# A change to a kernel

A Trainium2 kernel in raw Bass. Each change is traced through the code before it is run; then its result is given, and at the end why.

## The inputs

The reference program's inputs, by name, type and shape:

~~~text
L0_attn_x: float32 [8, 512, 128]
L0_attn_alpha: float32 []
L0_attn_Wq: float32 [128, 128]
L0_attn_bq: float32 [128]
L0_attn_Wk: float32 [128, 128]
L0_attn_bk: float32 [128]
L0_attn_Wv: float32 [128, 128]
L0_attn_bv: float32 [128]
L0_attn_W_o: float32 [16, 8, 8]
L0_attn_Wfc: float32 [128, 128]
L0_attn_bfc: float32 [128]
L0_ffn_router_w: float32 [8, 128]
L0_ffn_expert_bias: float32 [8]
L0_ffn_w1: float32 [8, 256, 128]
L0_ffn_w3: float32 [8, 256, 128]
L0_ffn_w2: float32 [8, 128, 256]
L0_ffn_sw1: float32 [2, 256, 128]
L0_ffn_sw3: float32 [2, 256, 128]
L0_ffn_sw2: float32 [2, 128, 256]
L1_attn_Wq: float32 [128, 128]
L1_attn_Wk: float32 [128, 128]
L1_attn_Wv: float32 [128, 128]
L1_attn_Wo: float32 [128, 128]
L1_ffn_w_g: float32 [8, 128]
L1_ffn_c_fc: float32 [8, 128, 512]
L1_ffn_c_proj: float32 [8, 512, 128]
~~~

## The kernel

This version passes the check below. Parts that the changes do not touch are left out, as marked.

~~~python
from contextlib import ExitStack
import concourse.bass as bass
from concourse import mybir
ALU = mybir.AluOpType
ACT = mybir.ActivationFunctionType
AX = mybir.AxisListType
F32 = mybir.dt.float32
F32R = mybir.dt.float32r
BF16 = mybir.dt.bfloat16
I32 = mybir.dt.int32
P = 128
B, S, D = 8, 512, 128
TOK = B * S
TPC = S // P
TILES = TOK // P
H, HD = 16, 8
# ... lines 17 to 29 left out
def macaron(nc, x, alpha, w_qkv0, bias_rows0, wo0, wo0_t, wfc0, router0, expert_bias, up0, down0,
            w_qkv1, wo1, router1, up1, down1, out, stop_after=99):
    ctx = ExitStack()
    with ctx:
# ... lines 34 to 37 left out
        ps = ctx.enter_context(nc.psum_tensor("ps", [P, 8, 512], F32))
        X = sb("X", [P, TILES, D])
        XT = sb("XT", [P, TOK])
        dn1 = sb("dn1", [P, U1, HB1, D])
        ident = sb("ident", [P, P])
        ident_b = sb("ident_b", [P, P], BF16)
        before = sb("before", [P, P], BF16)
# ... lines 45 to 58 left out
        xn = sb("xn", [P, TPC, D])
# ... lines 60 to 74 left out
        for n in names:
            kinds = ["tr_done", "xt_copied", "lg_done", "lg_copied", "var_ready", "rstd_ready", "xn_ready"]
            if n == "F1b":
                kinds = []
            if n in ("P", "F0a", "F1a"):
                kinds = [k for k in kinds if k != "lg_copied" and (k != "lg_done" or n == "P")]
            if n == "P":
                kinds.append("split_done")
            if n[0] == "F":
                kinds += ["split_done", "up_done", "pre_done", "hi_done", "lo_done", "down_done", "y_copied", "y_back", "x_added"]
                kinds += ["prod_done", "weighed"] if n[1] == "0" else ["sq_done", "lo_pool"]
# ... lines 86 to 92 stand in the diff
                          "t_ready", "y_exp", "pvh_done"]
            sems[n] = {k: sem(f"{n}_{k}") for k in kinds}
        ENGINES = 4
        LAG, RING, SLOTS = (4, 5), (5, 8), (4, 8)
        PART = 4
        AT = ({"y_copy": 4, "turn_back": 6, "add": 7, "root": 8, "apply": 9, "turn": 11, "copy": 12, "score": 14},
              {"y_copy": 5, "turn_back": 8, "add": 9, "root": 11, "apply": 13, "turn": 16, "copy": 18, "score": 20})
# ... lines 100 to 104 left out
        def norm_stats_vector(eng, s, i, c):
# ... lines 106 to 112 left out
            eng.tensor_scalar(var_eps[:, :], mv[:, :, 1], EPS, None, ALU.add).then_inc(s["var_ready"], 1)
# ... lines 114 to 120 left out
        def norm_logits_vector(eng, s, i, c, lay, bank=7):
            eng.wait_ge(s["lg_done"], i + 1)
            lg = ps[:, bank, 0:TPC * E].rearrange("p (t e) -> p t e", e=E)
            dst = logits[:, bass.ds(TPC * c, TPC), :]
            eng.tensor_tensor(dst, lg, ebias[:, lay, :].unsqueeze(1).to_broadcast([P, TPC, E]),
                              ALU.add).then_inc(s["lg_copied"], 1)
# ... lines 127 to 129 left out
        def norm_turn_tensor(eng, s, i, bank=6):
# ... lines 131 to 135 left out
        def norm_logits_tensor(eng, s, i, lay, bank=7, copies=1):
# ... lines 137 to 142 left out
        def norm_scalar(eng, s, i, c, lay, bank=6):
# ... lines 144 to 146 left out
            eng.activation(xT_c[:, :], ps[:, bank, :], ACT.Copy).then_inc(s["xt_copied"], 1)
            eng.activation(XT[:, bass.ds(c * S, S)], ps[:, bank, :], ACT.Copy).then_inc(s["xt_copied"], 1)
# ... lines 149 to 174 left out
        def all_chunks(eng, chunk):
            chunk(0, 0, 0)
            chunk(1, 1, 1)
            with eng.Fori(1, B // 2) as k:
                chunk(2 * k, 0, 2)
                chunk(2 * k + 1, 1, 2)
# ... lines 181 to 186 left out
        def ffn_tensor(eng, s, lay, XS, hl, yT, w_hi, w_lo, dn_hi, dn_lo, nxt, number):
# ... lines 188 to 206 left out
            def down(c, p, done, j):
# ... lines 208 to 215 left out
                if j == 0 and done == 0:
                    eng.wait_ge(dn_split, number + 1)
# ... lines 218 to 228 left out
            def chunk(c, p, done):
                for j in range(N):
                    up(c, p, done, j)
                    if j >= lag:
                        down(c, p, done, j - lag)
                    elif done:
                        down(c - 1, 1 - p, done - 1, N - lag + j)
                    if done:
                        if j == at["turn_back"]:
                            turn_back(c, 1 - p)
                        if nxt != "end" and j == at["turn"]:
                            norm_turn_tensor(eng, s, c - 1)
                        if nxt in (0, 1) and j == at["score"]:
                            norm_logits_tensor(eng, s, c - 1, nxt)
# ... lines 243 to 248 left out
        def copy_y_scalar(eng, s, N, yT, c, p):
            eng.wait_ge(s["down_done"], c * N)
            eng.wait_ge(s["y_back"], c)
            eng.activation(yT[:, :], ps[:, 4 + p, :], ACT.Copy).then_inc(s["y_copied"], 1)
        def gated_scalar(eng, s, h, hl, yT, nxt):
# ... lines 254 to 257 left out
            def top(c, done, j):
# ... lines 259 to 265 left out
                eng.activation(hl[:, 0, j % slots, :], h[:, j % ring, :], ACT.Copy).then_inc(s["hi_done"], 1)
            def chunk(c, p, done):
                for j in range(N):
                    n = c * N + j
                    eng.wait_ge(s["up_done"], n + 1)
                    if done * N + j >= ring:
                        eng.wait_ge(s["lo_done"], n - ring + 1)
                    eng.activation(h[:, j % ring, :], ps[:, (j * G) % 4, :], ACT.Silu).then_inc(s["pre_done"], 1)
                    if j >= 2:
                        top(c, done, j - 2)
                    elif done:
                        top(c - 1, done - 1, N + j - 2)
                    if done:
                        if j == at["y_copy"]:
                            copy_y_scalar(eng, s, N, yT, c, 1 - p)
                        if nxt != "end" and j == at["copy"]:
                            norm_scalar(eng, s, c - 1, c - 1, nxt)
# ... lines 283 to 288 left out
        def squared_scalar(eng, s, h, hl, yT, nxt):
# ... lines 290 to 293 left out
            def chunk(c, p, done):
                for j in range(N):
                    n = c * N + j
                    z = h[:, j % ring, :]
                    eng.wait_ge(s["pre_done"], n + 1)
                    eng.activation(z, z, ACT.Square).then_inc(s["sq_done"], 1)
                    if not on_pool(j):
                        if done * N + j >= slots:
                            eng.wait_ge(s["down_done"], n - slots + 1)
                        eng.wait_ge(s["sq_done"], n + 1)
                        eng.activation(hl[:, 0, j % slots, :], z, ACT.Copy).then_inc(s["hi_done"], 1)
                    if done:
                        if j == at["y_copy"]:
                            copy_y_scalar(eng, s, N, yT, c, 1 - p)
                        if nxt != "end" and j == at["copy"]:
                            norm_scalar(eng, s, c - 1, c - 1, nxt)
# ... lines 310 to 313 left out
        def add_y_vector(eng, s, c, p):
            eng.wait_ge(s["y_back"], c + 1)
            x_c = tiles_of(c - 1)
            eng.tensor_tensor(x_c, x_c, ps[:, 4 + p, :].rearrange("p (t d) -> p t d", d=D), ALU.add).then_inc(s["x_added"], 1)
# ... lines 318 to 326 left out
        def gated_vector(eng, s, h, hl, nxt):
# ... lines 328 to 335 left out
            def chunk(c, p, done):
                for j in range(N):
                    z = h[:, j % ring, :]
                    eng.wait_ge(s["pre_done"], c * N + j + 1)
                    eng.tensor_tensor(z, z, ps[:, (j * G + 1) % 4, :], ALU.mult).then_inc(s["prod_done"], 1)
                    if j >= 2:
                        rest(c, j - 2)
                    elif done:
                        rest(c - 1, N + j - 2)
                    if done:
                        between_vector(eng, s, c, p, j, at, nxt)
# ... lines 347 to 352 left out
        def squared_vector(eng, s, h, hl, cwb, loads, nxt):
# ... lines 354 to 361 left out
            def chunk(c, p, done):
# ... lines 363 to 388 left out
        def gated_gpsimd(eng, s, XS, h, cwb, loads, nxt):
            U, HB, G = ffn_shape(0)
            N, ring, at = U * HB, RING[0], AT[0]
            def chunk(c, p, done):
                eng.wait_ge(s["up_done"], c * N if done else 1)
                split_gpsimd(eng, s, XS, (c + 1) % B, 1 - p)
                for j in range(NSH * HB, N):
                    r = j - NSH * HB
                    z = h[:, j % ring, :]
                    if r % (E * HB // 2) == 0:
                        eng.wait_ge(weights_in[2 * r // (E * HB)], 16 * (loads + c + 1))
                    eng.wait_ge(s["prod_done"], c * N + j + 1)
                    eng.tensor_tensor(z, z, cwb[:, r // HB, :], ALU.mult).then_inc(s["weighed"], 1)
                    if done and nxt != "end" and j == at["root"]:
                        norm_gpsimd(eng, s, c - 1)
# ... lines 404 to 406 left out
        def squared_gpsimd(eng, s, XS, h, hl, nxt):
            U, HB, G = ffn_shape(1)
            N, slots, ring, at = U * HB, SLOTS[1], RING[1], AT[1]
            def chunk(c, p, done):
                eng.wait_ge(s["up_done"], c * N if done else 1)
                split_gpsimd(eng, s, XS, (c + 1) % B, 1 - p)
                for j in range(N):
                    if not on_pool(j):
                        continue
                    n = c * N + j
                    z, hi, lo = h[:, j % ring, :], hl[:, 0, j % slots, :], hl[:, 1, j % slots, :]
                    if done * N + j >= slots:
                        eng.wait_ge(s["down_done"], n - slots + 1)
                    eng.wait_ge(s["sq_done"], n + 1)
                    gate_gpsimd(eng)
                    eng.tensor_copy(hi, z)
                    eng.drain()
                    eng.tensor_tensor(lo, z, hi.bitcast(F32), ALU.subtract).then_inc(s["lo_pool"], 1)
                    if done and nxt != "end" and j == at["root"]:
                        norm_gpsimd(eng, s, c - 1)
# ... lines 427 to 429 left out
        def gate_gpsimd(eng):
            eng.tensor_tensor(gated[:, :], half_neg[:, 0:1], half_neg[:, 0:1], ALU.mult)
            eng.drain()
# ... lines 433 to 531 left out
        def route_buffers(scratch, oh_b):
            taken = [0]
# ... lines 534 to 557 left out
        def tail_steps(s, lay, rows_of, on, oT, rden, bank=OUT):
# ... lines 559 to 564 left out
            def divide_vector(eng, n, t):
# ... lines 566 to 569 left out
                eng.tensor_tensor(on[:, t, :].rearrange("p (h d) -> p h d", d=HD), v[:, :, 0:HD],
                                  rden.unsqueeze(2).to_broadcast([P, H, HD]), ALU.mult).then_inc(s["on_ready"], 1)
# ... lines 572 to 576 left out
            def copy_back_scalar(eng, n):
                eng.wait_ge(s["oT_tr"], n)
                eng.activation(oT[:, :], ps[:, bank, :], ACT.Copy).then_inc(s["oT_ready"], 1)
# ... lines 580 to 585 left out
            def residual_vector(eng, n, chunk):
                eng.wait_ge(s["o_done"], n)
                x_c = tiles_of(chunk)
                eng.tensor_tensor(x_c, x_c, ps[:, bank, :].rearrange("p (t d) -> p t d", d=D),
                                  ALU.add).then_inc(s["x_added"], 1)
# ... lines 591 to 599 left out
        with ExitStack() as st:
# ... lines 601 to 609 left out
            def body(block):
                s = sems["P"]
                @block.sync
                def _(eng):
                    eng.dma_start(X[:, :, :], x).then_inc(load["x"], 16)
                    for dst, src in ((rw[0], router0), (rw[1], router1), (wfc, wfc0), (qkv_w[0], w_qkv0),
                                     (qkv_w[1], w_qkv1), (out_w[1], wo1)):
                        eng.dma_start(dst[:, :], src).then_inc(load["small"], 16)
                    eng.dma_start(ebias[:, 0, :], expert_bias.to_broadcast([P, E])).then_inc(load["small"], 16)
                    eng.dma_start(alpha_s[:, :], alpha.to_broadcast([P, 1])).then_inc(load["small"], 16)
                    for n, dst in enumerate((bq_s, bk, bv, bfc)):
                        eng.dma_start(dst[:, :], bias_rows0[n:n + 1, :].to_broadcast([P, D])).then_inc(load["small"], 16)
                    eng.wait_ge(consts_ready, 1)
                    for h in range(H):
                        eng.dma_start(wo_t[h * HD:(h + 1) * HD, h * HD:(h + 1) * HD], wo0_t[h]).then_inc(load["small"], 16)
                    eng.dma_start(stage[:, :], up0).then_inc(load["up0"], 16)
                    eng.dma_start(dn0[:, :, :, :], down0).then_inc(load["rest"], 16)
                @block.gpsimd
                def _(eng):
# ... lines 629 to 652 left out
                def _(eng):
# ... lines 654 to 673 left out
                def _(eng):
                    for c in range(B):
                        eng.wait_ge(s["tr_done"], c + 1)
                        eng.activation(XT[:, c * S:(c + 1) * S], ps[:, c % 6, :], ACT.Copy).then_inc(s["xt_copied"], 1)
                    eng.wait_ge(load["up0"], 16)
                    eng.activation(up0_hi[:, :, :].rearrange("p u n -> p (u n)"), stage[:, :],
                                   ACT.Copy).then_inc(s["split_done"], 1)
                    eng.wait_ge(step, 1)
                    eng.activation(out_w[0][:, :], ps[:, 6, 0:D], ACT.Copy)
                    barrier(eng, 0)
                @block.vector
                def _(eng):
                    eng.wait_ge(load["x"], 16)
                    for c in range(B):
# ... lines 688 to 694 left out
                        eng.tensor_scalar(var_0[:, tiles[0]:tiles[0] + TPC], mv_0[:, tiles[0]:tiles[0] + TPC, 1], EPS,
                                          None, ALU.add).then_inc(s["var_ready"], 1)
# ... lines 697 to 715 left out
        def ffn_phase(name, lay, nxt):
# ... lines 717 to 721 left out
            number = ["F0a", "F0b", "F1a", "F1b"].index(name)
# ... lines 723 to 725 left out
            with ExitStack() as st:
# ... lines 727 to 742 left out
                def body(block):
# ... lines 744 to 746 left out
                    def _(eng):
                        if lay == 1:
                            eng.wait_ge(bar, ENGINES * b0)
                            eng.dma_start(w_raw, up1).then_inc(load["up1"], 16)
                            eng.dma_start(dn1[:, :, :, :], down1).then_inc(load["dn1"], 16)
                        weights_sync(eng, s, lay, cw_t, cwb, m0 + 3, number)
                    @block.tensor
                    def _(eng):
                        route_tensor(eng, buf, n0, lay)
                        turn_weights_tensor(eng, m0)
                        if lay == 1:
                            eng.wait_ge(up1_split, load_number)
                        ffn_tensor(eng, s, lay, XS, hl, yT, w_hi, w_lo, dn_hi, dn_lo, nxt, number)
                        barrier(eng, b0)
                    @block.scalar
                    def _(eng):
                        eng.preload_act_table(ACT.Exp)
                        eng.activation(XS[:, 0, 0, :], XT[:, 0:S], ACT.Copy).then_inc(xs_top, 1)
                        if lay == 0:
                            eng.activation(dn_hi[:, :, :, :], dn_raw[:, :, :, :], ACT.Copy).then_inc(dn_top, 1)
                        route_scalar(eng, buf, n0)
                        if lay == 1:
                            eng.preload_act_table(ACT.Sqrt)
                            eng.wait_ge(load["up1"], 16 * load_number)
                            eng.activation(w_top, w_raw, ACT.Copy).then_inc(up1_top, 1)
                            eng.wait_ge(load["dn1"], 16 * load_number)
                            eng.activation(dn_hi[:, :, :, :], dn_raw[:, :, :, :], ACT.Copy).then_inc(dn_top, 1)
# ... lines 774 to 782 left out
                    def _(eng):
                        route_vector(eng, buf, n0, lay, load_number)
                        eng.wait_ge(xs_top, number + 1)
                        eng.tensor_tensor(XS[:, 0, 1, :], XT[:, 0:S], XS[:, 0, 0, :].bitcast(F32),
                                          ALU.subtract).then_inc(s["split_done"], 1)
                        if lay == 1:
                            eng.wait_ge(up1_top, load_number)
                            eng.tensor_tensor(w_rest, w_raw, w_top.bitcast(F32), ALU.subtract).then_inc(up1_split, 1)
                        eng.wait_ge(dn_top, number + 1)
                        eng.tensor_tensor(dn_lo[:, :, :, :], dn_raw[:, :, :, :], dn_hi[:, :, :, :].bitcast(F32),
                                          ALU.subtract).then_inc(dn_split, 1)
                        if lay == 0:
                            gated_vector(eng, s, h, hl, nxt)
                        else:
                            squared_vector(eng, s, h, hl, cwb, B * number, nxt)
                        barrier(eng, b0)
                    @block.gpsimd
                    def _(eng):
                        if lay == 1:
                            flags = buf[9][:, 0, :]
                            eng.memset(flags, 1.0)
                            eng.drain()
                            eng.memset(flags.rearrange("p (e n) -> p e n", e=E)[:, :, 0:1], 0.0)
                            eng.drain().then_inc(restart_ready, 1)
                        if lay == 0:
                            gated_gpsimd(eng, s, XS, h, cwb, B * number, nxt)
                        else:
                            squared_gpsimd(eng, s, XS, h, hl, nxt)
                        barrier(eng, b0)
# ... lines 812 to 815 left out
        def attn0():
            name, lay, nxt = "A0", 0, 0
            UNITS = 4 * TPC
            HALVES = 2 * UNITS
            TURNED = 3 * TPC
            BEHIND, LAST = 8, 10
            TURN, OUT0, SPARE = 3, 6, 7
# ... lines 823 to 826 left out
            with ExitStack() as st:
                def ab(n, shape, dt=F32):
                    return sb(f"{name}_{n}", shape, dt, st)
# ... lines 830 to 833 left out
                KT = ab("KT", [P, 4, S], F32R)
                KZ = ab("KZ", [P, 2, 4, S], F32R)
                QZ = ab("QZ", [P, 2, 4, S], F32R)
                OT = ab("OT", [P, 4, S])
                rden = ab("rden", [P, H])
                on, oT = xn, xT_c
                PT = dn1[:, :, :, :].rearrange("p u b d -> p (u b d)").rearrange("p (n k b q) -> p n k b q", n=4, k=2, b=2)
                xa = ab("xa", [P, S])
                qs = ab("qs", [P, 2, TPC, D])
                v_new = ab("v_new", [P, TPC, D])
                (turn_out, divide, turn_back, copy_back, project_out, residual) = tail_steps(
                    s, lay, lambda t, g: OT[:, g, t * P:(t + 1) * P], on, oT, rden[:, :], SPARE)
# ... lines 846 to 854 stand in the diff
                    return h % 3
                def two(bank, w0, w1):
                    return ps[:, bank, :].rearrange("p (b w) -> p b w", b=2)[:, :, w0:w1]
                def group_turn(n):
                    return (n // 4) * 3 + n % 4
                def body(block):
                    @block.gpsimd
                    def _(eng):
                        eng.iota(dist_i, pattern=[[1, WIN]], base=-HALO, channel_multiplier=-1)
# ... lines 864 to 870 stand in the diff
                        eng.memset(KA[:, :, :, 3 * HD:3 * HD + 1].bitcast(F32), 1.0)
                        eng.drain().then_inc(pad_ready, 1)
                        def three(a, k):
                            return a[:, :, :, k * HD:(k + 1) * HD].rearrange("p t h r -> p (t h) r")
                        def rows_q(k, p):
                            q3 = qs[:, 0].rearrange("p t (h d) -> p (t h) d", d=HD)
                            qa = QA[:, p]
                            gate_gpsimd(eng)
# ... lines 879 to 882 left out
                            eng.drain().then_inc(s["asm_done"], 1)
                        def rows_k(k):
                            k3 = qs[:, 1].rearrange("p t (h d) -> p (t h) d", d=HD)
                            gate_gpsimd(eng)
                            eng.tensor_copy(three(KA, 0), k3)
                            eng.tensor_copy(three(KA, 2), k3)
# ... lines 889 to 901 stand in the diff
                            eng.tensor_tensor(VA[:, m, :, 0:HD], v_new[:, m, :].rearrange("p (h d) -> p h d", d=HD),
                                              bv[:, :].rearrange("p (h d) -> p h d", d=HD),
                                              ALU.add).then_inc(s["va_ready"], 1)
                        eng.wait_ge(s["qs_ready"], 1)
# ... lines 906 to 919 stand in the diff
                            eng.wait_ge(s["qk_tr"], turned + 3)
# ... lines 921 to 935 stand in the diff
                        eng.preload_act_table(ACT.Exp)
                        eng.activation(col[:, 17:18], alpha_s[:, :], ACT.Exp, scale=-1.0).then_inc(step, 1)
                        eng.wait_ge(step, n0 + 3)
                        eng.activation(col[:, 22:23], ps[:, 0, 0:1], ACT.Exp, scale=-1.0).then_inc(step, 1)
                        def input_scalar(chunk):
                            eng.activation(xa[:, :], XT[:, bass.ds(chunk * S, S)], ACT.Copy).then_inc(s["xs_ready"], 1)
                        def take_v(k):
                            eng.wait_ge(s["pj_done"], 3 * (k + 1))
                            if not (isinstance(k, int) and k == 0):
                                eng.wait_ge(s["va_ready"], TPC * k)
                            eng.activation(v_new[:, :, :].rearrange("p t d -> p (t d)"), ps[:, SPARE, :],
                                           ACT.Copy).then_inc(s["v_taken"], 1)
# ... lines 948 to 959 stand in the diff
                            for i in range(2):
                                eng.wait_ge(s["s2_done"], 2 * n + i + 1)
                                if not (isinstance(n, int) and n < 4):
                                    eng.wait_ge(s["pv_done"], n - 3)
                                eng.activation(PT[:, m, i, :, w0:w1], two(4 + i, w0, w1),
                                               ACT.Exp).then_inc(s["exp_done"], 1)
                        def copy_out(c, g):
                            eng.wait_ge(s["pv_done"], UNITS * c + 4 * g + 4)
                            eng.wait_ge(s["on_tr"], TPC * (c + 1))
                            eng.activation(OT[:, g, :], ps[:, OUT0, :], ACT.Copy).then_inc(s["ot_copied"], 1)
# ... lines 970 to 972 left out
                        def chunk(c, p, done):
                            first = done == 0
                            for n in range(UNITS):
                                if n % 4 == (LAST + 3) % 4:
# ... lines 977 to 979 left out
                                    elif not first:
                                        copy_out(c - 1, (v + UNITS) // 4)
                                g = n // 4
                                number = 2 + TURNED * c + group_turn(n)
                                if n % 4 == 0:
                                    take_turned(number, KT[:, (g + 1) % 4, :])
                                if n % 4 == 1:
                                    take_turned(number, QT[:, (g + 1) % 2, :])
                                if n % 4 == 2:
                                    if first and g == 0:
# ... lines 990 to 996 stand in the diff
                                elif not first:
                                    weights(c - 1, u + UNITS)
                                if n == 1:
                                    take_v(c)
                                if n == 2:
                                    eng.wait_ge(s["pj_done"], 3 * (c + 1))
# ... lines 1003 to 1006 left out
                                    copy_back(eng, c)
                        all_chunks(eng, chunk)
                        for n in range(LAST):
# ... lines 1010 to 1016 stand in the diff
                                norm_scalar(eng, s, B, B - 2, nxt, SPARE)
                        copy_out(B - 1, 3)
                        copy_back(eng, B)
                        norm_scalar(eng, s, B + 1, B - 1, nxt, SPARE)
                        barrier(eng, b0)
                    @block.vector
                    def _(eng):
# ... lines 1024 to 1030 left out
                        eng.scalar_tensor_tensor(out=col[:, 8:16], in0=col[:, 0:B], scalar=-1.0, in1=col[:, 0:B],
                                                 op0=ALU.mult, op1=ALU.max)
                        eng.reciprocal(col[:, 19:20], col[:, 18:19])
                        eng.drain()
                        eng.tensor_reduce(col[:, 16:17], col[:, 8:16], AX.X, ALU.add)
                        eng.tensor_scalar(col[:, 20:21], col[:, 19:20], -1.0, 1.0, ALU.mult, ALU.add)
                        eng.drain()
                        eng.tensor_tensor(col[:, 18:19], col[:, 20:21], col[:, 8:9], ALU.mult)
                        eng.tensor_scalar(col[:, 21:22], col[:, 16:17], col[:, 19:20], 1.0 / (B * D), ALU.mult, ALU.mult)
                        eng.drain()
# ... lines 1041 to 1048 stand in the diff
                        eng.scalar_tensor_tensor(out=dist[:, 1, :], in0=dist[:, 0, :], scalar=-1.0, in1=dist[:, 0, :],
                                                 op0=ALU.mult, op1=ALU.max)
                        eng.drain()
                        eng.tensor_scalar(dist[:, 2, :], dist[:, 1, :], 2.0, None, ALU.mult)
                        eng.wait_ge(step, n0 + 4)
                        eng.tensor_scalar(col[:, 18:19], col[:, 22:23], 1.0, None, ALU.add)
# ... lines 1055 to 1057 left out
                        eng.tensor_scalar(col[:, 21:22], col[:, 19:20], 96.0, 24.0, ALU.mult, ALU.add)
                        eng.drain()
                        eng.tensor_scalar(mask[:, :], dist[:, 2, :], col[:, 21:22], NEG, ALU.is_gt, ALU.mult)
                        eng.drain()
                        for b in range(2):
                            eng.tensor_copy(mask_b[:, b * WIN:(b + 1) * WIN], mask[:, :])
                        eng.drain().then_inc(step, 1)
                        def take_q(k):
# ... lines 1066 to 1071 stand in the diff
                                                     in1=bq_s[:, :].unsqueeze(1).to_broadcast([P, TPC, D]),
                                                     op0=ALU.mult, op1=ALU.add).then_inc(s["qs_ready"], 1)
                        def take_k(k):
                            eng.wait_ge(s["pj_done"], 3 * k + 2)
                            if not (isinstance(k, int) and k == 0):
                                eng.wait_ge(s["asm_done"], 2 * k)
                            eng.tensor_tensor(qs[:, 1], ps[:, SPARE, :].rearrange("p (t d) -> p t d", d=D),
                                              bk[:, :].unsqueeze(1).to_broadcast([P, TPC, D]),
                                              ALU.add).then_inc(s["qs_ready"], 1)
                        take_q(0)
                        take_k(0)
                        def maxima(c, p, n):
                            g, t = n // 4, n % 4
                            _, _, w0, w1 = window(t)
                            for i in range(2):
                                h = 2 * n + i
                                eng.wait_ge(s["sc_done"], c * HALVES + h + 1)
                                eng.sem_inc(s["half_begun"], 1)
# ... lines 1090 to 1094 left out
                                last.then_inc(s["m_ready"], 1)
                        def chunk(c, p, done):
                            first = done == 0
                            for n in range(UNITS):
                                maxima(c, p, n)
                                if n == 0:
                                    norm_stats_vector(eng, s, c, older(c))
                                if n == 1:
                                    norm_apply_vector(eng, s, c, older(c))
                                if n == 5:
                                    norm_logits_vector(eng, s, c, older(c), nxt, SPARE)
                                if n == 6:
# ... lines 1107 to 1112 stand in the diff
                                    if n == 15:
                                        residual(eng, c, last_chunk(c))
                        all_chunks(eng, chunk)
# ... lines 1116 to 1126 left out
                    def _(eng):
# ... lines 1128 to 1131 left out
                        def project(part):
# ... lines 1133 to 1135 left out
                            last.then_inc(s["pj_done"], 1)
                        def turn(number, src, g):
                            eng.wait_ge(s["taken"], number)
# ... lines 1139 to 1143 left out
                            last.then_inc(s["qk_tr"], 1)
                        def scores(c, n, first):
                            g, t = n // 4, n % 4
                            lo, hi, w0, w1 = window(t)
                            for i in range(2):
                                h = 2 * n + i
                                if h >= 3:
                                    eng.wait_ge(s["m_ready"], c * HALVES + h - 2)
                                elif not first and h < 2:
                                    eng.wait_ge(s["m_ready"], c * HALVES + h - 1)
# ... lines 1154 to 1165 stand in the diff
                                eng.matmul(two(4 + i, w0, w1), ident_b[:, :],
                                           mask_b[:, :].rearrange("p (b w) -> p b w", b=2)[:, :, w0:w1], start=True,
                                           stop=False, skip_group_check=True)
                                eng.matmul(two(4 + i, w0, w1), KT[:, g, m * P:(m + 1) * P],
                                           QZ[:, g % 2, 2 * i:2 * i + 2, lo:hi], start=False, stop=True,
                                           skip_group_check=True).then_inc(s["s2_done"], 1)
                        def outputs(c, u):
                            g, m = u // 4, u % 4
                            n = UNITS * c + u
                            lo, hi, w0, w1 = window(m)
                            eng.wait_ge(s["exp_done"], 2 * n + 2)
                            if g == 0:
                                eng.wait_ge(s["va_ready"], TPC * c + m + 1)
# ... lines 1179 to 1184 left out
                            last.then_inc(s["pv_done"], 1)
                        eng.wait_ge(s["xs_ready"], 1)
                        project(0)
                        eng.wait_ge(s["qs_ready"], 1)
                        project(1)
                        eng.wait_ge(step, n0 + 5)
                        eng.wait_ge(s["asm_done"], 2)
                        turn(0, KA, 0)
                        turn(1, QA[:, 0], 0)
                        def chunk(c, p, done):
                            first = done == 0
                            for n in range(UNITS):
                                g = n // 4
                                if n % 4 == 0:
                                    if first and g == 0:
# ... lines 1200 to 1206 stand in the diff
                                    outputs(c, v)
                                elif not first:
                                    outputs(c - 1, v + UNITS)
                                number = 2 + TURNED * c + group_turn(n)
                                if n % 4 == 0:
                                    if g == 3:
                                        eng.wait_ge(s["asm_done"], 2 * (c + 2))
                                    turn(number, KA, (g + 1) % 4)
                                if n % 4 == 1:
                                    turn(number, QA[:, p if g < 3 else 1 - p], (g + 1) % 4)
                                if n % 4 == 2:
                                    if g > 0:
                                        eng.wait_ge(s["m_ready"], c * HALVES + 8 * g)
                                        turn(number, QA[:, p], g - 1)
                                    elif not first:
                                        eng.wait_ge(s["m_ready"], c * HALVES)
                                        turn(number, QA[:, 1 - p], 3)
                                    else:
                                        eng.wait_ge(s["taken"], number)
                                        eng.sem_inc(s["qk_tr"], 1)
# ... lines 1227 to 1231 left out
                                if n == 1:
                                    eng.wait_ge(s["qs_ready"], 2 * (c + 1))
# ... lines 1234 to 1236 left out
                                if n == 3:
                                    eng.wait_ge(s["v_taken"], c + 1)
# ... lines 1239 to 1241 left out
                                if n == 6:
                                    eng.wait_ge(s["lg_copied"], c + 2)
                                    eng.wait_ge(s["xs_ready"], c + 2)
                                    project(0)
                                if n == 7:
                                    eng.wait_ge(s["qs_ready"], 2 * (c + 1) + 1)
                                    project(1)
                                if not first:
                                    if n == 9:
                                        eng.wait_ge(s["qs_ready"], 2 * (c + 2))
# ... lines 1252 to 1257 left out
                        all_chunks(eng, chunk)
                        for n in range(LAST):
                            outputs(B - 1, n + UNITS - LAST)
                            if n == 2:
# ... lines 1262 to 1268 stand in the diff
                            if n == 5:
                                norm_logits_tensor(eng, s, B, nxt, SPARE, 2)
                        eng.wait_ge(s["lg_copied"], B + 2)
                        for t in range(TPC):
                            turn_out(eng, B, t)
                        turn_back(eng, B)
                        project_out(eng, B)
# ... lines 1276 to 1281 stand in the diff
            name, lay, nxt = "A1", 1, 1
            s = sems[name]
            b0 = state["bar"]
            state["bar"] += 1
            GR = H // 2
# ... lines 1287 to 1294 left out
            with ExitStack() as st:
                def ab(n, shape, dt=F32):
                    return sb(f"{name}_{n}", shape, dt, st)
# ... lines 1298 to 1302 left out
                KT = ab("KT", [P, GR, S], F32R)
# ... lines 1304 to 1310 left out
                TURN = 3
# ... lines 1312 to 1327 left out
                pad_ready = sem("A1_pad_ready")
# ... lines 1329 to 1367 left out
                def take_k_vector(eng, k, bank):
# ... lines 1369 to 1375 left out
                    eng.scalar_tensor_tensor(out=KA[:, :, 8:16], in0=k3, scalar=-2.0, in1=KA[:, :, 0:8].bitcast(F32),
                                             op0=ALU.mult, op1=ALU.subtract).then_inc(s["k_taken"], 1)
# ... lines 1378 to 1380 left out
                def take_v_vector(eng, k, bank):
                    eng.wait_ge(s["v_done"], k + 1)
                    eng.wait_ge(s["pvh_done"], k * PAIRS + 1)
                    eng.tensor_copy(VA[:, 0:TPC * H * VC].rearrange("p (h r) -> p h r", r=VC)[:, :, 0:HD],
                                    rows_of_bank(bank)).then_inc(s["v_taken"], 1)
# ... lines 1386 to 1410 left out
                def assemble_gpsimd(eng, k):
# ... lines 1412 to 1425 left out
                    eng.drain().then_inc(s["asm_done"], 1)
                def turn_tensor(eng, k, i, bank=ROWS):
# ... lines 1428 to 1433 left out
                    last.then_inc(s["qk_tr"], 1)
                def turned_vector(eng, k, i, bank=ROWS):
                    eng.wait_ge(s["qk_tr"], k * TURNS + i + 1)
                    eng.tensor_copy((QT, KT)[i % 2][:, i // 2, :], ps[:, bank, :]).then_inc(s["turned"], 1)
# ... lines 1438 to 1450 left out
                def add_back_vector(eng, n, chunk):
                    eng.wait_ge(s["o_done"], n)
                    eng.tensor_tensor(xa[:, :].rearrange("p (t d) -> p t d", d=D), tiles_of(chunk),
                                      ps[:, ROWS, :].rearrange("p (t d) -> p t d", d=D), ALU.add).then_inc(s["x_added"], 1)
# ... lines 1455 to 1461 left out
                    eng.tensor_scalar(var_eps[:, :], mv[:, :, 1], EPS, None, ALU.add).then_inc(s["var_ready"], 1)
# ... lines 1463 to 1487 left out
                def body(block):
                    @block.gpsimd
                    def _(eng):
# ... lines 1491 to 1497 left out
                        eng.drain().then_inc(pad_ready, 1)
                        eng.sem_inc(s["t_ready"], UR)
                        eng.sem_inc(s["rstd_ready"], 1)
                        def add(c, m, h):
                            eng.wait_ge(s["s_ready"], c * H + h + 1)
                            eng.tensor_tensor(flat(y_slot(m, h)), flat(y_slot(m, h)), flat(Um[:, h % UR]),
                                              ALU.add).then_inc(s["t_ready"], 1)
# ... lines 1505 to 1531 left out
                    def _(eng):
# ... lines 1533 to 1557 left out
                    def _(eng):
# ... lines 1559 to 1644 left out
                    def _(eng):
# ... lines 1646 to 1810 left out
        with nc.Block() as block:
            @block.sync
            def _(eng):
                eng.wait_ge(bar, ENGINES * state["bar"])
                eng.dma_start(out, X[:, :, :]).then_inc(stored, 16)
                eng.wait_ge(stored, 16)
# ... lines 1817 to 1856 left out
~~~

## The check

Each version is built for the chip and then run in the instruction-level simulator with its race detector on. The run must end, and the outputs must be finite and agree with the reference within bounds. A version can fail by a data race, a semaphore race, a deadlock, NaN or inf, wrong values, a read of memory that it has not written, or a refusal by the build. The simulator fills memory that was never written with NaN and refuses most reads of bytes that still belong to an earlier tile.

## Change 1, to the kernel above

~~~diff
--- before.py
+++ after.py
@@ -86,7 +86,7 @@
             if n[0] == "A":
                 kinds += ["asm_done", "qk_tr", "ot_copied", "on_tr", "on_ready", "oT_tr", "oT_ready", "o_done", "x_added"]
             if n == "A0":
-                kinds += ["xs_ready", "pj_done", "qs_ready", "v_taken", "va_ready", "taken", "kz_ready", "sc_done", "half_begun", "m_ready", "s2_done", "exp_done", "pv_done"]
+                kinds += ["xs_ready", "pj_done", "qs_ready", "v_taken", "va_ready", "taken", "kz_ready", "sc_done", "half_begun", "m_ready", "s2_done", "exp_done", "qz_ready", "pv_done"]
             if n == "A1":
                 kinds += ["q_done", "k_done", "v_done", "q_taken", "k_taken", "v_taken", "sums_ready", "sides_ready",
                           "recip_ready", "xa_ready", "xv_ready", "turned", "d_done", "g_done", "dp_vector", "u_ready", "s_ready",
@@ -846,9 +846,14 @@
                 dist = OT[:, 0:2, :].rearrange("p a q -> p (a q)").rearrange("p (a w) -> p a w", w=WIN)
                 dist_i = OT[:, 2, 0:WIN].bitcast(I32)
                 mask = ab("mask", [P, WIN])
-                own = ab("own", [P, 4])
                 mask_b = ab("mask_b", [P, 2 * WIN], BF16)
                 pad_ready = sem("A0_pad_ready")
+                def resting(n):
+                    if n == 6:
+                        return xn[:, :, :].rearrange("p t d -> p (t d)")
+                    return qs[:, 0].rearrange("p t d -> p (t d)")
+                def spreads(k):
+                    return 64 * k
                 def older(c):
                     return (c + (B - 2)) % B
                 def half_bank(h):
@@ -864,7 +869,7 @@
                         eng.memset(QA[:, :, :, :, :].rearrange("p c t h r -> p (c t h r)").bitcast(F32), 0.0)
                         eng.memset(KA[:, :, :, :].rearrange("p t h r -> p (t h r)").bitcast(F32), 0.0)
                         eng.memset(VA[:, :, :, :].rearrange("p t h r -> p (t h r)"), 0.0)
-                        for a in (QZ,):
+                        for a in (KZ, QZ):
                             eng.memset(a[:, :, :, :].rearrange("p n j q -> p (n j q)").bitcast(F32), 0.0)
                         eng.drain()
                         eng.memset(VA[:, :, :, HD:HD + 1], 1.0)
@@ -889,13 +894,6 @@
                             eng.drain()
                             eng.tensor_tensor(three(KA, 1), k3, three(KA, 0).bitcast(F32), ALU.subtract)
                             eng.drain().then_inc(s["asm_done"], 1)
-                        def spread(number, g):
-                            eng.wait_ge(s["taken"], number + 1)
-                            gate_gpsimd(eng)
-                            for j in range(4):
-                                last = eng.tensor_scalar(KZ[:, g % 2, j, :], KT[:, g, :].bitcast(F32), own[:, j:j + 1],
-                                                         None, ALU.mult)
-                            last.then_inc(s["kz_ready"], 1)
                         def values(c, done, m):
                             if done:
                                 eng.wait_ge(s["pv_done"], UNITS * (c - 1) + 13 + m)
@@ -906,14 +904,11 @@
                         rows_q(0, 0)
                         eng.wait_ge(s["qs_ready"], 2)
                         rows_k(0)
-                        spread(0, 0)
                         def chunk(c, p, done):
                             turned = 2 + TURNED * c
                             norm_gpsimd(eng, s, c)
-                            spread(turned, 1)
                             x_c = tiles_of(c)
                             eng.tensor_tensor(x_c, x_c, bfc[:, :].unsqueeze(1).to_broadcast([P, TPC, D]), ALU.add)
-                            spread(turned + 3, 2)
                             eng.wait_ge(s["v_taken"], c + 1)
                             values(c, done, 0)
                             eng.wait_ge(s["qs_ready"], 2 * (c + 1) + 1)
@@ -921,15 +916,37 @@
                             rows_q(c + 1, 1 - p)
                             values(c, done, 1)
                             values(c, done, 2)
-                            spread(turned + 6, 3)
                             values(c, done, 3)
                             eng.wait_ge(s["qs_ready"], 2 * (c + 2))
                             rows_k(c + 1)
-                            spread(turned + 9, 0)
                         all_chunks(eng, chunk)
                         norm_gpsimd(eng, s, B)
                         norm_gpsimd(eng, s, B + 1)
                         barrier(eng, b0)
+                    @block.sync
+                    def _(eng):
+                        def spread_keys(number, g):
+                            eng.wait_ge(s["taken"], number + 1)
+                            for j in range(4):
+                                r = 32 * j
+                                eng.dma_start(KZ[r:r + 32, g % 2, j, :].bitcast(F32),
+                                              KT[r:r + 32, g, :].bitcast(F32)).then_inc(s["kz_ready"], 16)
+                        def spread_queries(number, n):
+                            eng.wait_ge(s["taken"], number + 1)
+                            for j in range(4):
+                                r = 32 * j
+                                eng.dma_start(QZ[r:r + 32, (n // 4 + 3) % 2, j, :].bitcast(F32),
+                                              resting(n)[r:r + 32, :]).then_inc(s["qz_ready"], 16)
+                        eng.wait_ge(pad_ready, 1)
+                        spread_keys(0, 0)
+                        def chunk(c, p, done):
+                            turned = 2 + TURNED * c
+                            for g in range(4):
+                                spread_keys(turned + 3 * g, (g + 1) % 4)
+                                if done or g > 0:
+                                    spread_queries(turned + 3 * g + 2, 4 * g + 2)
+                        all_chunks(eng, chunk)
+                        spread_queries(2 + TURNED * B, 2)
                     @block.scalar
                     def _(eng):
                         norm_credits_scalar(eng, s)
@@ -948,12 +965,16 @@
                         def take_turned(number, dst):
                             eng.wait_ge(s["qk_tr"], number + 1)
                             eng.activation(dst, ps[:, TURN, :], ACT.Copy).then_inc(s["taken"], 1)
-                        def take_shifted(number, dst):
+                        def take_shifted(number, n, c):
+                            if n == 10:
+                                eng.wait_ge(s["asm_done"], 2 * (c + 1) + 1)
+                            elif n == 14:
+                                eng.wait_ge(s["qz_ready"], spreads(4 * c + 2))
+                            elif n == 2:
+                                eng.wait_ge(s["qz_ready"], spreads(4 * c - 1))
                             eng.wait_ge(s["qk_tr"], number + 1)
-                            for j in range(4):
-                                r = 32 * j
-                                last = eng.activation(dst[r:r + 32, j, :], ps[r:r + 32, TURN, :], ACT.Copy)
-                            last.then_inc(s["taken"], 1)
+                            eng.activation(resting(n).bitcast(F32R), ps[:, TURN, :],
+                                           ACT.Copy).then_inc(s["taken"], 1)
                         def weights(c, u):
                             m, n = u % 4, UNITS * c + u
                             _, _, w0, w1 = window(m)
@@ -990,7 +1011,7 @@
                                         eng.wait_ge(s["qk_tr"], number + 1)
                                         eng.sem_inc(s["taken"], 1)
                                     else:
-                                        take_shifted(number, QZ[:, (g + 3) % 2])
+                                        take_shifted(number, n, c)
                                 u = n - BEHIND
                                 if u >= 0:
                                     weights(c, u)
@@ -1010,7 +1031,7 @@
                             if n % 4 == (LAST + 3) % 4 and n < LAST - 1:
                                 copy_out(B - 1, (n - LAST + UNITS) // 4)
                             if n == 2:
-                                take_shifted(2 + TURNED * B, QZ[:, 1])
+                                take_shifted(2 + TURNED * B, 2, B)
                             if n < BEHIND:
                                 weights(B - 1, n + UNITS - BEHIND)
                             if n == 3:
@@ -1041,8 +1062,6 @@
                         eng.scalar_tensor_tensor(out=col[:, 20:21], in0=col[:, 18:19], scalar=ident[:, 0:1],
                                                  in1=col[:, 21:22], op0=ALU.mult, op1=ALU.add)
                         eng.drain().then_inc(step, 1)
-                        eng.tensor_reduce(own[:, :], ident[:, :].rearrange("p (j r) -> p j r", r=32)[:, :, 0:3 * HD],
-                                          AX.X, ALU.add)
                         eng.wait_ge(pad_ready, 1)
                         eng.tensor_copy(dist[:, 0, :], dist_i)
                         eng.drain()
@@ -1066,6 +1085,8 @@
                             eng.wait_ge(s["pj_done"], 3 * k + 1)
                             if not (isinstance(k, int) and k == 0):
                                 eng.wait_ge(s["asm_done"], 2 * k - 1)
+                            if not (isinstance(k, int) and k <= 1):
+                                eng.wait_ge(s["qz_ready"], spreads(4 * (k - 1)))
                             eng.scalar_tensor_tensor(out=qs[:, 0],
                                                      in0=ps[:, SPARE, :].rearrange("p (t d) -> p t d", d=D),
                                                      scalar=INV_SQRT,
@@ -1107,6 +1128,8 @@
                                     take_q(c + 1)
                                 if n == 7:
                                     take_k(c + 1)
+                                if n == 9:
+                                    eng.wait_ge(s["qz_ready"], spreads(4 * c + 1))
                                 if not first:
                                     if 9 <= n < 9 + TPC:
                                         divide(eng, c, n - 9)
@@ -1154,12 +1177,12 @@
                                 eng.matmul(two(half_bank(h), w0, w1), QT[:, g % 2, t * P:(t + 1) * P],
                                            KZ[:, g % 2, 2 * i:2 * i + 2, lo:hi], start=True,
                                            stop=True).then_inc(s["sc_done"], 1)
-                        def shifted(c, u, taken=None):
+                        def shifted(c, u):
                             g, m = u // 4, u % 4
                             n = UNITS * c + u
                             lo, hi, w0, w1 = window(m)
                             if m == 0:
-                                eng.wait_ge(s["taken"], taken or 2 + TURNED * c + (6, 9, 12, 15)[g])
+                                eng.wait_ge(s["qz_ready"], spreads(4 * c + g + 1))
                             for i in range(2):
                                 if not (isinstance(n, int) and n == 0):
                                     eng.wait_ge(s["exp_done"], 2 * n - 1 + i)
@@ -1200,7 +1223,7 @@
                                         eng.wait_ge(s["taken"], 2)
                                     else:
                                         eng.wait_ge(s["taken"], TURNED * c + (1, 4, 7, 10)[g])
-                                    eng.wait_ge(s["kz_ready"], TPC * c + g + 1)
+                                    eng.wait_ge(s["kz_ready"], spreads(TPC * c + g + 1))
                                 scores(c, n, first)
                                 v = n - LAST
                                 if v >= 0:
@@ -1262,7 +1285,7 @@
                                 eng.wait_ge(s["m_ready"], B * HALVES)
                                 turn(2 + TURNED * B, QA[:, 1], 3)
                             if n < BEHIND:
-                                shifted(B - 1, n + UNITS - BEHIND, 2 + TURNED * B + 1 if n == 4 else None)
+                                shifted(B - 1, n + UNITS - BEHIND)
                             if n == 3:
                                 eng.wait_ge(s["x_added"], B - 1)
                                 norm_turn_tensor(eng, s, B, SPARE)
@@ -1276,6 +1299,7 @@
                         eng.wait_ge(s["x_added"], B)
                         norm_turn_tensor(eng, s, B + 1, SPARE)
                         norm_logits_tensor(eng, s, B + 1, nxt, SPARE, 2)
+                        eng.wait_ge(s["kz_ready"], spreads(TPC * B + 1))
                         barrier(eng, b0)
                 run(name, body)
         def attn1():
~~~

### Trace

1. Hunks in order.
 - Semaphores: `qz_ready` is added to A0.
 - Helpers: `own` goes; `resting(n)` (xn for n == 6, otherwise `qs[:, 0]`) and `spreads(k)` = 64k arrive.
 - GpSimd: KZ joins QZ in the zero memset. `spread` and its five calls go.
 - Sync: new block. `spread_keys` and `spread_queries` each issue four 32-partition DMAs of +16.
 - Scalar: `take_shifted` makes one copy to `resting(n)`, with waits at n = 10, 14 and 2.
 - Vector: the `own` reduce goes. `take_q` and n == 9 gain `qz_ready` waits.
 - Tensor: `shifted` waits on `qz_ready`, the `kz_ready` count is scaled by 64, and one last `kz_ready` wait is added.

2. Do the `kz_ready` counts agree? `spread_keys(0, 0)` gives 64, and each chunk then adds four spreads. Group g of chunk c waits for `spreads(TPC * c + g + 1)`: 64 at c = 0, g = 0; 128 at g = 1; 64·33 at the end. The total is 1 + 4·8 = 33 spreads. Agreed.

3. Can spread k+1's increments meet the wait for spread k? The Trainium skill, on why a DMA increments by 16, warns that two DMAs in flight on one semaphore can fill each other's count. Here spread k+1 needs `taken` from a `turn` that the tensor queue issues at n % 4 == 0, after its own `kz_ready` wait in that iteration. All 64 of spread k have arrived by then. The four DMAs inside one spread are only awaited as a total. Closed by the tensor wait ahead of `scores(c, n, first)`.

4. The same for `qz_ready`. Chunk 0 issues at g = 1, 2, 3 (64, 128, 192); chunk 1 at g = 0 makes 256. So (c, g) completes spread 4c + g. `shifted(c, u)` of group g needs (c, g + 1), and waits for `spreads(4 * c + g + 1)`. Waits fall at n = 8 and 12, then n = 0 and 4 of the next chunk; the query turns that start the following spreads are at n = 10, 14, 2 and 6. Each wait precedes the next issue. The tail spread is number 2 + 12B and makes 4B. Agreed.

5. Is xn free for n == 6? The tensor queue's turn at n = 6 follows the norm's transposes of xn. The visible tail places them at n == 3; the chunk's own call is left out. The next writer is `divide` at n = 9, behind the new `spreads(4 * c + 1)` on the vector queue. The visible order is consistent.

6. Is `qs[:, 0]` free? At n = 10 scalar waits for `asm_done` 2(c+1)+1, which is `rows_q(c + 1)`. At n = 14 it waits for spread 4c+2, and at n = 2 for 4c−1. `take_q(c + 1)` waits for spread 4c. For k = 1 the skip is right, since chunk 0 has no g = 0 spread. Every reuse has a line.

7. Does the n = 10 wait deadlock? `rows_q(c + 1)` needs, among others, `take_q` (vector n = 6), `v_taken` (scalar n = 1), `qk_tr` turned + 3 (tensor n = 2), and `pv_done` 16(c−1)+13 (tensor n = 6, fed by scalar n = 4). None needs scalar n ≥ 10. No cycle is visible.

8. Masked rows: `own` selected only rows 0..23 of each 32-row block, so row 24 of KZ was 0. The DMA now copies row 24, which is 1.0 from `KA[:, :, :, 3 * HD:3 * HD + 1]`. Does that alter the scores? If QA's column 24 holds an older chunk's shift (the maxima lines are left out), the first-pass score moves by one constant per query and head. The later shift absorbs it in a softmax up to a common factor, which the division removes. That changes scale, and no error is shown.

9. Overwriting KZ and QZ: the spread for group g + 1 rewrites the half read by group g − 1's scores. It waits for `taken` of a turn queued after those scores, and matmuls complete in program order. QZ0 at n = 14 follows shifted n = 8..11, and QZ1 at n = 10 follows n = 4..7. The zero rows are covered by `pad_ready`.

10. Now the waits that left with GpSimd's `spread`: `taken` ≥ 1 ahead of the chunks, and in each chunk `taken` ≥ turned+1, +4, +7 and +10. What else did they order? `rows_k(c + 1)` rewrites all of KA. In chunk c the tensor queue reads KA at n = 0, 4 and 8 (`turn(number, KA, (g + 1) % 4)`), and at n = 12 only after `asm_done` 2(c+2). The read at n = 8 has number turned + 6. The removed `spread(turned + 6, 3)`, ahead of `rows_k`, waited for `taken` turned + 7, which that very turn enables.

11. What still orders `rows_k(c + 1)` after the n = 8 turn? For c ≥ 1, `values(c, done, 3)` waits for `pv_done` 16(c−1)+16. `outputs(c - 1, 15)` supplies it at tensor n = 9, after the turn. That covers chunks 1 to 7.

12. Chunk 0 has done = 0, so `if done:` skips every `pv_done` wait. GpSimd's remaining waits are:
 - `v_taken` ≥ 1;
 - `qs_ready` ≥ 3;
 - `qk_tr` ≥ turned + 3 = 5 (the turn at n = 2);
 - `qs_ready` ≥ 4.
 The last comes from `take_k(1)` on vector at n == 7, which waits for `pj_done` ≥ 5. Tensor's `project(1)` at n == 7 supplies that. None reaches tensor n = 8.

13. Could the n = 8 turn be forced earlier by another path? It is number 8, following the g = 2 `kz_ready` wait (192) and `scores(0, 8)`, which needs `m_ready` 15 from vector's n = 7 maxima. Nothing on GpSimd's path to `rows_k(1)` waits for `qk_tr` 9, `taken` 9 or `sc_done` 17. So `eng.tensor_copy(three(KA, 0), k3)` for chunk 1 and the transpose of KA's group 3 for chunk 0 touch the same SBUF bytes unordered. GpSimd also has less queued before `rows_k` now.

14. Neighbouring removal: `spread(turned + 9, 0)` closed the chunk. The next KA write is a chunk later, ordered by step 11. `x_c` plus `bfc` lost its neighbouring waits too; later `asm_done` increments carry it to its visible consumer.

15. Weighing: counts, resting buffers and the softmax constant hold. The one fault is the unordered write-after-read on KA in chunk 0, missing on every schedule even if the transpose wins in time. A race detector should report it before any value is compared. Forecast: a data race between GpSimd's `rows_k(1)` and the tensor turn of KA at n = 8.

Verdict before the run: it fails with a data race (chance of passing: 9 in 100).

### Result

The version failed with a data race.

~~~text
RaceCondition: Single-core race (core 0)
WRITE(A0_KA) without proper synchronization with prior op READ(A0_KA) which is PE instruction #1647, but this WRITE is only synchronized with PE instructions through #1644.
Prior Instruction I-5726 :  PE Matmult wait:S[A0_taken]>=8 out=[dt.float32@ps_set+1536:[[4096, 128], [1, 128]]] in=[dt.float32@ident_set:[[128, 128], [1, 128]], dt.float32@A0_KA_set+384:[[2048, 128], [1, 128]]] start_tensor_calc=True stop_tensor_calc=True is_transpose=True tile_size=(128, 128) tile_position=(0, 0) 
Current Instruction I-3134 :  PL TensorCopy out=[dt.float32r@A0_KA_set:[[2048, 128], [32, 64], [1, 8]]] in=[dt.float32@A0_qs_set+512:[[1024, 128], [1, 512]]] 
~~~

## Trying a fix

Steps 10 to 13 found it. `A0_taken>=8`, `ps_set+1536` (bank 3) and `A0_KA_set+384` (group 3) mark turn 8; the TensorCopy is `rows_k(1)`. PE #1647 lies beyond the covered #1644. `rows_k` needs `qk_tr` ≥ `turned + 7` directly before it.

~~~diff
--- before.py
+++ after.py
@@ -919,4 +919,5 @@
                             values(c, done, 3)
                             eng.wait_ge(s["qs_ready"], 2 * (c + 2))
+                            eng.wait_ge(s["qk_tr"], turned + 7)
                             rows_k(c + 1)
                         all_chunks(eng, chunk)
~~~

Turn `turned + 6` raises `qk_tr` to `turned + 7` on its last transpose, so every read of KA at n = 0, 4 and 8 precedes the write. The turn at n = 12 waits for `rows_k`; nothing visible before n = 8 does, so no cycle is expected. Other dropped orderings appear covered. What remains is a second race in left-out lines, or wrong values from row 24, where a stale shift may grow the exponent. Chance of passing: 82 in 100.

The patched version passed the check.

The run confirms that the wait on `qk_tr` for `turned + 7` closes the race on KA, with no deadlock and values within bounds; the patched version was not run on a chip. The patch cures the fault and keeps both spreads on the sync queue. It gives up nothing wanted: `rows_k(1)` may not start before the turn at n = 8 has completed. In chunks 1 to 7 the `pv_done` wait already gave that order. The printed lines show no second place to mend.

## Why change 1 failed

The deciding rule is the Trainium skill's, in its architecture overview: engines run in parallel and only semaphores order them. Before the change `spread(turned + 6, 3)` stood ahead of `rows_k(c + 1)` on GpSimd, and its wait on `taken` protected KA, although it was written for KT. A chip could transpose chunk 1's keys into chunk 0's group 3 (not run).

The trace in hindsight. The forecast before the run was right. Steps 10 to 13 decided it: the removed `taken` wait, the skipped `pv_done` wait in chunk 0, and turn number 8 outside GpSimd's path.

One detail in step 12 is false. "(the turn at n = 2)" does not exist in chunk 0: there PE waits for `taken` and runs `eng.sem_inc(s["qk_tr"], 1)`. The value 5 stands. The list in step 12 also leaves out any wait inside `norm_gpsimd`, whose lines are not printed. Step 10's "rewrites all of KA" is too wide: `rows_k` writes columns 0 to 23 of each head's 32, in all four groups, and the transpose reads those columns.

Step 8 rests on left-out maxima lines, and step 14's `x_c` remark does not name its consumer. Step 5 leans on a left-out norm call, and its "The next writer is `divide` at n = 9" does not hold in chunk 0, where `if not first:` skips `divide`. The patched version passes without touching these places, so the simulator raised no fault there.

To carry over. When a block moves from one engine's queue to another, list the waits it held and check each later read or write on the old queue against the other engines' accesses that those waits ordered before it. Do this separately for the first trip, where `if done:` skips the substitutes.
